# A change to a kernel

A Trainium2 kernel in Tile. Each change is traced through the code before it is run; then its result is given, and at the end why.

## The inputs

From the reference program:

~~~python
kernel_name = 'mk_gnn_resnorm_d1_gnn_r16_466f2a'
~~~

The reference program's inputs, by name, type and shape:

~~~text
x: float32 [3125, 128]
src: int32 [100000]
dst: int32 [100000]
edge_type_5: int32 [100000]
L0_gnn_W_Q: float32 [5, 8, 128, 16]
L0_gnn_W_K: float32 [5, 8, 128, 16]
L0_gnn_W_V: float32 [5, 8, 128, 16]
L0_gnn_attn_bias: float32 [5, 8]
L0_gnn_out_proj_w: float32 [128, 128]
L0_gnn_out_proj_b: float32 [128]
L0_gnn_ln_gamma: float32 [128]
L0_gnn_ln_beta: float32 [128]
~~~

## The kernel

This version passes the check below. Parts that the changes do not touch are left out, as marked.

~~~python
import math
from contextlib import ExitStack
import concourse.bass as bass
import concourse.tile as tile
from concourse import mybir
from concourse._compat import with_exitstack
from concourse.masks import make_identity
F32 = mybir.dt.float32
BF16 = mybir.dt.bfloat16
I32 = mybir.dt.int32
AF = mybir.ActivationFunctionType
ALU = mybir.AluOpType
AX = mybir.AxisListType
PSUM = bass.MemoryType.PSUM
DRAM = bass.MemoryType.DRAM
P = 128
N = 3125
NT = 25
NP = NT * P
R = 5
HEADS = 8
HD = 16
H = 128
E = 100000
C = 782
EP = P * C
NROW = R * NP
QW = H + HEADS
KVW = 2 * H
SW = H + 2 * HEADS
J = 34
NG = C // J
LN_EPS = 1e-5
NEWTON = 0.5 ** (1.0 / 3.0)
BIG = 1e30
NEG4 = -4e9
GE = 512
T = GE // P
NGR = -(-E // GE)
HG = 99
HR = NGR - HG
G3 = 3
STEPS = [NGR % G3] + [G3] * (NGR // G3)
NST = len(STEPS)
G0 = [sum(STEPS[:k]) for k in range(NST + 1)]
AT = [(k, i) for k in range(NST) for i in range(STEPS[k])]
WN = 25
WR = WN * R
RH = 3
QN = 8
QR = QN * R
NTILE = -(-E // P)
LANES = R * HEADS
L3 = G3 * LANES
SEG = 64
WIDE = GE + 2 * SEG
MW = WIDE + 1
PADS = GE - SEG - (E - (NGR - 1) * GE) + (2 * HG - NGR) * (GE - SEG)
PW = H + HEADS
FAR = 4000
KVB = 4
KVA = 3
EARLY0 = 2
EARLY = 63
# ... lines 65 to 71 stand in the diff
TB = T * G3 + 1
SHUT = -(2.0 ** 126)
@with_exitstack
def gnn_kernel(
    ctx: ExitStack,
    tc: tile.TileContext,
    x: bass.AP,
    src: bass.AP,
    dst: bass.AP,
    edge_type: bass.AP,
    w_q: bass.AP,
    w_k: bass.AP,
    w_v: bass.AP,
    attn_bias: bass.AP,
    out_w: bass.AP,
    out_b: bass.AP,
    gamma: bass.AP,
    beta: bass.AP,
    out: bass.AP,
):
    nc = tc.nc
    flag = ctx.enter_context(tc.tile_pool(name="flag", bufs=1))
    n_bad_i = flag.tile([1, 1], I32, name="n_bad_i")
    with tc.manual_schedule():
        windowed_path(
            tc, n_bad_i, x, src, dst, edge_type, w_q, w_k, w_v, attn_bias, out_w, out_b,
            gamma, beta, out,
        )
    n_bad = nc.values_load(n_bad_i[0:1, 0:1], min_val=0, max_val=1 << 22)
    with tc.If(n_bad > 0, label="general"):
        general_path(
            tc, x, src, dst, edge_type, w_q, w_k, w_v, attn_bias, out_w, out_b, gamma, beta, out
        )
assert G0[-1] == NGR
def slack(b):
    n = min(P * b, N)
    e = E * n / N
    return int(5.0 * max(e * (1 - e / E), 0.0) ** 0.5) + 16 if 0 < n < N else 0
def full_at(b):
    last = P * E // N * (b + 1) + slack(b + 1)
    return -(-min(E, last) // GE) - 1 if b < NT - 1 else NGR - 1
def tiles_of(g):
    return -(-min(GE, E - g * GE) // P)
def block_of(g):
    return min(
        b for b in range(NT)
        if b == NT - 1 or P * E // N * (b + 1) - slack(b + 1) >= min(E, (g + 1) * GE)
    )
def windowed_path(
    tc, n_bad_i, x, src, dst, edge_type, w_q, w_k, w_v, attn_bias, out_w, out_b, gamma, beta, out
):
    nc = tc.nc
    def behind(gather, other):
        if other is not None:
            tc.add_manual_dep(
                gather.ins,
                other.ins.name,
                mybir.DependencyInfo(mybir.DependencyClass.Sync, mybir.DependencyReason.DATA),
                reason="leave",
            )
    ctx = ExitStack()
    const = ctx.enter_context(tc.tile_pool(name="const", bufs=1))
    dram = ctx.enter_context(tc.tile_pool(name="dram", bufs=1, space=DRAM))
    kv_d = dram.tile([((NT - 1) * P + 64) * R, KVW], F32, name="kv_d")
    q_d = dram.tile([NP * R * 3, H], BF16, name="q_d")
    key_d = dram.tile([NGR, GE], BF16, name="key_d")
    msk_d = dram.tile([NGR, MW], BF16, name="msk_d")
    def keep(name, shape, dt=F32):
        return const.tile(shape, dt, name=name)
    idx = keep("idx", [P, T, NGR], I32)
    nkey = keep("nkey", [P, T, NGR])
    over = keep("over", [P, NGR, R])
    shut = keep("shut", [P, R, NT0], BF16)
    first = keep("first", [1, NGR], I32)
    first15 = keep("first15", [1, NGR * T], I32)
    oT = keep("oT", [P, N + WN])
    out_wT = keep("out_wT", [P, H])
    gamma_t = keep("gamma_t", [P, H])
    beta_t = keep("beta_t", [P, H])
    floor = keep("floor", [L3, 1])
# ... lines 152 to 162 left out
    load = pre.enter_context(tc.tile_pool(name="load", bufs=1))
    pps = pre.enter_context(tc.tile_pool(name="pps", bufs=1, space=PSUM))
    work = pre.enter_context(tc.tile_pool(name="work", bufs=2))
    zero = load.tile([P, GE], BF16, name="zero")
    nc.vector.memset(zero, 0.0)
    none = pps.tile([P, GE], F32, name="none", tag="pr", bufs=4)
# ... lines 169 to 172 left out
    ident = keep("ident", [P, P])
    make_identity(nc, ident)
# ... lines 175 to 178 left out
    at, step = T * G0[EARLY0 + 1] * P, T * G3 * P
# ... lines 180 to 207 left out
    def load_rows(name, a, pad):
        t = load.tile([HG, 2, GE], I32, name=name)
        nc.vector.memset(t[:, 1, :], pad)
        nc.sync.dma_start(t[:, 0, :], a[: HG * GE].rearrange("(g i) -> g i", i=GE))
        nc.sync.dma_start(
            t[: HR - 1, 1, :], a[HG * GE : (NGR - 1) * GE].rearrange("(g i) -> g i", i=GE)
        )
        return t
    def last_row(t, a):
        rest = E - (NGR - 1) * GE
        nc.sync.dma_start(
            t[HR - 1 : HR, 1, :rest], a[(NGR - 1) * GE :].rearrange("(g i) -> g i", g=1)
        )
    mid = SEG + 1
    dst_w = load.tile([HG, 2, mid + GE + SEG], I32, name="dst_w")
    nc.vector.memset(dst_w[:, 1, :], FAR)
    nc.vector.memset(dst_w[:, 0, :mid], -1)
    def rows_of(first, n):
        return bass.AP(
            tensor=dst.tensor, offset=dst.offset + first * GE - mid, ap=[[GE, n], [1, mid + GE + SEG]]
# ... lines 228 to 230 left out
    dst_r = dst_w[:, :, mid : mid + GE]
# ... lines 232 to 236 left out
    nc.sync.dma_start(
        dst_w[0:1, 0, mid:], dst[: GE + SEG].rearrange("(g i) -> g i", g=1)
    )
    rest = E - (NGR - 1) * GE
    nc.sync.dma_start(
        dst_w[HR - 1 : HR, 1, : mid + rest],
        dst[(NGR - 1) * GE - mid :].rearrange("(g i) -> g i", g=1),
# ... lines 244 to 260 left out
    lane = iota("lane", [[LANES, G3], [HEADS, R], [1, HEADS]], L3, mult=-1, pool=load)
# ... lines 262 to 287 left out
    def early_turned_up(name, t):
# ... lines 289 to 291 left out
        nc.tensor.transpose(es, f, ident[:EARLY, :EARLY])
        return es
    def early_types():
        nc.vector.tensor_scalar(
            nkx, early_turned_up("early_typ", early_typ), -float(P), row_of,
            op0=ALU.mult, op1=ALU.subtract,
# ... lines 298 to 302 left out
    def early_gather(n, leave=None):
        for _ in range(n):
            if not early_due:
                return
            e = early_due.pop(0)
# ... lines 308 to 317 left out
    def turn(b):
        tp = pps.tile([P, P], F32, name="tp", tag="tr", bufs=2)
        nc.tensor.transpose(tp, xn[:, b, :], ident)
# ... lines 321 to 325 left out
    for n, d0 in enumerate(range(0, HD, 4)):
# ... lines 327 to 329 left out
        for d in range(4):
            nc.tensor.transpose(
                wp[:, d].rearrange("h s r k -> h (s r k)"), wn[:, d0 + d :: HD],
                ident[: 2 * R * HEADS, : 2 * R * HEADS],
# ... lines 334 to 343 left out
    def query_weights(d0):
        wnq = held["wnq"]
        wp = pps.tile([P, 8, R, HEADS], F32, name="wpq", tag="wp", bufs=2)
        for d in range(8):
            nc.tensor.transpose(
                wp[:, d].rearrange("h r k -> h (r k)"), wnq[:, d0 + d :: HD],
                ident[: R * HEADS, : R * HEADS],
# ... lines 351 to 356 left out
    def begins():
        ends = load.tile([HG, 2, T + 1], F32, name="ends")
        nc.vector.tensor_copy(ends[:, :, :T], dst_r[:, :, ::P])
        nc.vector.tensor_copy(ends[:, :, T], dst_r[:, :, GE - 1])
        for s in range(2):
# ... lines 362 to 364 left out
            for t in range(T):
                nc.tensor.matmul(
                    rows[:, :, t], ends[:, s, t : t + 1], ident[:HG, :n], start=True, stop=True
                )
            nc.tensor.matmul(tails, ends[:, s, T:], ident[:HG, :n], start=True, stop=True)
# ... lines 370 to 377 left out
            if s:
                at = NTILE - 1 - HG * T
                nc.vector.tensor_copy(lrf[:, 0, NGR - 1 :], lr)
                nc.vector.tensor_tensor(
                    last, lrf[:, 0, NGR - 1 :],
                    rows.rearrange("o g t -> o (g t)")[:, at : at + 1], op=ALU.subtract,
# ... lines 384 to 390 left out
        nc.vector.tensor_tensor(
            gap[:, 1:], firsts[:, 1:], firsts[:, : NGR - 1], op=ALU.subtract
# ... lines 393 to 410 left out
    def weights_b():
        for i in range(G3):
            nc.sync.dma_start(
                floor[i * LANES : (i + 1) * LANES, :],
# ... lines 415 to 417 left out
    def project_weights():
        nc.vector.tensor_scalar(floor, floor, -4.0, NEG4, op0=ALU.mult, op1=ALU.add)
        nc.vector.tensor_tensor(lift, lift, beta_t[0:1, :], op=ALU.subtract)
        op_ = pps.tile([P, P], F32, name="op_", tag="tr", bufs=2)
        nc.tensor.transpose(op_, ow, ident)
# ... lines 423 to 461 left out
    kvrow = load.tile([HG, 2, GE], F32, name="kvrow")
    keyr = load.tile([HG, 2, GE], F32, name="keyr")
    near = load.tile([HG, 2, T], F32, name="near")
    typr = load.tile([HG, 2, GE], F32, name="typr")
    def keys_a():
# ... lines 467 to 469 left out
        for s in range(2):
            nc.vector.tensor_scalar(
                keyr[:, s, :], dst_r[:, s, :], basef[:, s : s + 1], float(R),
                op0=ALU.subtract, op1=ALU.mult,
# ... lines 474 to 479 left out
    def keys_b():
        nc.vector.tensor_tensor(keyr, keyr, typ_r, op=ALU.add)
        keyb = load.tile([HG, 2, GE], BF16, name="keyb")
        nc.vector.tensor_tensor(
# ... lines 484 to 486 left out
            op=ALU.subtract,
# ... lines 488 to 496 left out
    def masks_a():
        nc.vector.memset(msk[:, :, WIDE:], -BIG)
        nc.vector.tensor_tensor(
            msk[:, :, :WIDE], dst_w[:, :, :WIDE], dst_w[:, :, 1 : WIDE + 1], op=ALU.not_equal
        )
    def masks_b():
        nc.vector.tensor_scalar_mul(msk[:, :, :WIDE], msk[:, :, :WIDE], -BIG)
        to_rows(msk_d, msk)
    def along(a, s, put):
        ep = pps.tile([P, T, HG], F32, name="ep", tag="wp", bufs=2)
        for t in range(T):
            nc.tensor.transpose(ep[:, t, :], a[:, s, t * P : (t + 1) * P], ident[:HG, :HG])
# ... lines 509 to 514 left out
    def turn_types(s):
        ep = pps.tile([P, HG, T], F32, name="et", tag="wp", bufs=2)
        for t in range(T):
            nc.tensor.transpose(ep[:, :, t], typr[:, s, t * P : (t + 1) * P], ident[:HG, :HG])
# ... lines 519 to 528 left out
    srt = load.tile([HG, 2, GE], BF16, name="srt")
    def sorted_rows():
        nc.vector.tensor_tensor(
            srt[:, :, : GE - 1], dst_r[:, :, : GE - 1], dst_r[:, :, 1:], op=ALU.is_gt
        )
    def count_rows():
        nc.vector.tensor_reduce(vio[:HG, 0:1], srt[:, :, : GE - 1], AX.XY, ALU.add)
    def short_rows():
        nc.vector.tensor_tensor(
            srt[:, :, : GE - SEG], dst_r[:, :, : GE - SEG], dst_r[:, :, SEG:], op=ALU.is_equal
        )
    def count_short():
        nc.vector.tensor_reduce(vio[:HG, 1:2], srt[:, :, : GE - SEG], AX.XY, ALU.add)
    def wide_ends():
        nc.vector.tensor_tensor(lrf[:, 1, :], lrf[:, 0, :], frf, op=ALU.subtract)
# ... lines 544 to 559 left out
    def short_tiles():
        spans = load.tile([HG, 2, T], F32, name="spans")
        nc.vector.tensor_tensor(
            spans, dst_r[:, :, P - 1 :: P], dst_r[:, :, ::P], op=ALU.subtract
# ... lines 564 to 578 left out
    def types(s, rs):
        def run():
# ... lines 581 to 584 left out
        return run
# ... lines 586 to 588 left out
    side = {
# ... lines 590 to 618 left out
    live = {}
    def groups(k):
        return range(G0[k], G0[k + 1]) if 0 <= k < NST else ()
    def starts(table, a, b, engine):
        _, at = nc.values_load_multi_w_load_instructions(
            table[0:1, a:b],
            engines=[engine],
            min_val=0,
            max_val=(N - 1) * (R * 3 if table is first15 else 1),
            skip_runtime_bounds_check_because="destinations are nodes",
# ... lines 629 to 636 left out
    def spot(k):
        n = (B0[k + 1] - B0[k]) * P
        hot = ahead.tile([3 * QR, TB * P], BF16, name="hot", bufs=1)
        kt = live.pop(("kt", k))
# ... lines 641 to 658 left out
    def turned_q(b):
        tp = pps.tile([P, P], F32, name="tp", tag="tr", bufs=2)
        nc.tensor.transpose(tp, xn[:, b, :], ident)
# ... lines 662 to 670 left out
    def parts_q(b, c0, c1):
        pr, q3 = made["pr", b, c0], made["q3", b][:, c0:c1]
        nc.vector.tensor_tensor(pr, pr, q3[:, :, 0, :], op=ALU.subtract)
        nc.scalar.copy(q3[:, :, 1, :], pr)
        marks.append(
            nc.vector.tensor_tensor(q3[:, :, 2, :], pr, q3[:, :, 1, :], op=ALU.subtract)
        )
    for b in range(NT):
        if b + 2 < NT:
            xT[b + 2] = turn(b + 2)
        table(b, xT.pop(b))
        for f in side.get(b, ()):
# ... lines 683 to 710 left out
    ps = ctx.enter_context(tc.tile_pool(name="ps", bufs=1, space=PSUM))
    late = kv_tile("kv_late", KVB - KVA)
    mid = ps.tile([P, 4 * P], F32, name="mid")
    qe = ps.tile([P, T * G3, H], F32, name="qe")
    fin = ps.tile([P, 4 * P], F32, name="fin")
    flow = ctx.enter_context(tc.tile_pool(name="flow", bufs=2))
    def place(k):
        at = k % KVB
# ... lines 719 to 732 left out
    tiles = [
        [
            q for q in range(T * G0[k], min(T * G0[k + 1], NTILE))
            if q > T * G0[k] or k - 1 not in early_at
        ]
        for k in range(NST)
# ... lines 739 to 750 left out
                leave,
            )
            issued.append(q)
    def point(k, j, leave):
        at = k + (j + 1) / POINTS
        at += KV_LEAD - (KV_LEAD - KV_LOW) * min(max(at / (NST - 3), 0.0), 1.0)
        whole = min(int(at), NST)
        n = sum(len(t) for t in tiles[:whole])
        if whole < NST:
            n += int((at - whole) * len(tiles[whole]) + 1e-6)
        gather(leave, n - len(issued))
    def turn_q(b):
        tp = mid[:, 3 * P :]
        nc.tensor.transpose(tp, xn[:, b, :], ident)
        live["tp", b] = tp
    def turned(b):
        live["xT", b] = xT = flow.tile([P, P], F32, name="xTq", bufs=1)
        nc.scalar.copy(xT, live.pop(("tp", b)))
    def queries(b, c0, c1):
        if c0 == 0:
            live["q3", b] = flow.tile([P, R, 3, H], BF16, name="q3", bufs=2)
        pr = fin[:, : (c1 - c0) * H].rearrange("p (c h) -> p c h", h=H)
        nc.tensor.matmul(pr, live["xT", b], wq[:, c0:c1, :], start=True, stop=True)
        live["pr", b, c0] = pr, live["q3", b][:, c0:c1], c1 - c0
    def first_part(b, c0):
        pr, q3, n = live["pr", b, c0]
        nc.scalar.copy(q3[:, :, 0, :], pr)
    def remainder(b, c0):
        pr, q3, n = live.pop(("pr", b, c0))
        nc.vector.tensor_tensor(pr, pr, q3[:, :, 0, :], op=ALU.subtract)
        live["rem", b, c0] = pr, q3
    def second_part(b, c0):
        rem, q3 = live["rem", b, c0]
        nc.scalar.copy(q3[:, :, 1, :], rem)
    def third_part(b, c0):
        rem, q3 = live.pop(("rem", b, c0))
        nc.vector.tensor_tensor(q3[:, :, 2, :], rem, q3[:, :, 1, :], op=ALU.subtract)
    def store_q(b):
        live.pop(("xT", b))
        store_rows(b, live.pop(("q3", b)))
    def fetch_masks(k):
        n = len(groups(k))
        live["mk", k] = mk = flow.tile([L3, MW], BF16, name="mk", bufs=2)
        rows = msk_d[G0[k] : G0[k] + n]
        nc.sync.dma_start(
            mk[: n * LANES, :],
            bass.AP(tensor=rows.tensor, offset=rows.offset, ap=[[MW, n], [0, LANES], [1, MW]]),
        )
    def spread_q(k):
        hot, qw = live.pop(("hot", k)), live.pop(("qw", k))
        n = B0[k + 1] - B0[k]
        dest = [qe[:, j, :] for j in range(min(n, T * G3))]
        if k == 0:
            live["qe0"] = qe0 = fin[:, :H]
            dest = [qe0] + dest
        for j in range(n):
            spread = nc.tensor.matmul(
                dest[j], hot[:, j * P : (j + 1) * P], qw[:, j, :], start=True, stop=True
            )
        return spread
    def heads(a):
        return a.rearrange("p g (k d) -> p g k d", d=HD)
    def products(k):
        a, b = B0[k], B0[k + 1]
        if k == 0:
            ((kv, c0, c1),) = runs(0, 1)
            nc.vector.tensor_tensor(
                kv[:, c0, :H], kv[:, c0, :H], live.pop("qe0"), op=ALU.mult
            )
            a = 1
        n = 0
        for kv, c0, c1 in runs(a, b):
            m = n + c1 - c0
            made = nc.vector.tensor_tensor(
                kv[:, c0:c1, :H], kv[:, c0:c1, :H], qe[:, n:m], op=ALU.mult
            )
            n = m
        return made
    def lanes_of(k):
        if ("lx", k) not in live:
# ... lines 831 to 836 stand in the diff
            a,
            lg[:, :, None, :].to_broadcast([P, n, R, HEADS]).rearrange(
                "p (g u) r k -> p g u r k", g=m
            ),
            shut[:, :, q0 : q0 + n].rearrange("p r n -> p n r")[:, :, :, None].to_broadcast(
                [P, n, R, HEADS]
            ).rearrange("p (g u) r k -> p g u r k", g=m),
            op=ALU.add,
        )
    def logits(k):
        n = len(groups(k))
        lx = lanes_of(k)
        live["lt", k] = ps.tile([P, T * GE // 2], F32, name="lt")
        into = lx.rearrange("p (u j) r k -> p j u r k", u=T)
        a, m = max(B0[k], 1), B0[k + 1] - max(B0[k], 1)
        if k == 0:
            l0 = spare[:, T * G3 :]
            ((kv, c0, c1),) = runs(0, 1)
            nc.vector.tensor_reduce(l0, heads(kv[:, c0:c1, :H]), AX.X, ALU.add)
            closed(into[:, 0:1, T - 1 :], l0, 0)
            nc.vector.memset(lx[P - SEG :, (T - 2) * (G3 + 1)], 0.0)
        lg = spare[:, :m]
        n = 0
        for kv, c0, c1 in runs(a, B0[k + 1]):
            made = nc.vector.tensor_reduce(
                lg[:, n : n + c1 - c0], heads(kv[:, c0:c1, :H]), AX.X, ALU.add
            )
            n += c1 - c0
        live["lg", k] = lg
        return made
    def closed_lanes(k):
        n, lg, lx = len(groups(k)), live.pop(("lg", k)), live["lx", k]
        into = lx.rearrange("p (u j) r k -> p j u r k", u=T)
        a, m = max(B0[k], 1), lg.shape[1]
        if m == T * n:
            closed(into[:, 1 : n + 1], lg, a)
        else:
            closed(into[:, 1:n], lg[:, : T * (n - 1)], a)
            closed(into[:, n : n + 1, : T - 1], lg[:, T * (n - 1) :], a + T * (n - 1))
            nc.vector.memset(lx[:SEG, (T - 1) * (G3 + 1) + n], 0.0)
    def pass_on(k):
        n = len(groups(k))
        if k + 1 < NST:
            lanes_of(k + 1)
            new, old = (
                live["lx", j].rearrange("p (u j) r k -> p u j (r k)", u=T)[:, T - 2 :]
                for j in (k + 1, k)
# ... lines 884 to 902 stand in the diff
        nc.scalar.activation(at, wide_at, AF.Abs, bias=nkx[:, e : e + 1], scale=1.0)
        nc.scalar.activation(at, at, AF.Relu, bias=1.0, scale=-1.0)
    def early_turn(k, lt):
        e, at = early_at[k], live.pop("diag")
        for c0, c1 in ((0, GE), (GE, R * P)):
            nc.tensor.matmul(lt[:, c0:c1], xg[:, e, :], at[:, c0:c1], start=True, stop=True)
        live["xr"] = flow.tile([P, R * P], F32, name="xr", bufs=1)
    def early_turned(lt):
        nc.scalar.copy(live["xr"], lt[:, : R * P])
    def early_rows(k):
        xr = live.pop("xr")
        live["rows"] = rows = mid[:, P : 3 * P]
        for r in range(R):
            nc.tensor.matmul(
                rows, xr[:, r * P : (r + 1) * P], wkv[:, r].rearrange("h s c -> h (s c)"),
                start=(r == 0), stop=(r == R - 1),
            )
# ... lines 920 to 943 stand in the diff
        ls = live["ls", k]
        nc.scalar.activation(ls[:n], ls[:n], AF.Exp, scale=-0.25)
    def turn_exps(k):
        n = len(groups(k))
        ls = live.pop(("ls", k))
        ex = mid[:, : T * n * HEADS].rearrange("p (t k) -> p t k", k=HEADS)
        for t in range(T):
            nc.tensor.matmul(
                ex.rearrange("p (i t) k -> p t i k", t=T)[:, t],
                ls[: n * LANES, t * P : (t + 1) * P],
                gather_heads[: n * LANES, :n], start=True, stop=True,
            )
        live["ex", k] = ex
    def weights(k):
        n = T * len(groups(k))
        live["wv", k] = wv = flow.tile([P, T * G3, PW], F32, name="wv")
        return nc.scalar.copy(wv[:, :n, H:], live["ex", k])
    def weigh(k, g0=0, g1=None):
        a, b = T * g0, T * (len(groups(k)) if g1 is None else g1)
        wv, ex = live["wv", k], live["ex", k]
        kv, at = place(k)
        return nc.vector.tensor_tensor(
            heads(wv[:, a:b, :H]), heads(kv[:, at + a : at + b, H:]),
            ex[:, a:b, :, None].to_broadcast([P, b - a, HEADS, HD]), op=ALU.mult,
        )
    def places(g):
        k, i = AT[g]
        if k == NST - 1:
            at = end_slot()[:, i * T * WR :][:, : T * WR].rearrange("p (t w) -> p t w", t=T)
        else:
            at = flow.tile([P, T, WR], F32, name="at", bufs=5)
        n = tiles_of(g)
        for t in range(n):
            nc.scalar.activation(
                at[:, t, :], row_at[:, :WR], AF.Abs, bias=nkey[:, t, g : g + 1], scale=1.0
            )
        live["at", g] = at
        return nc.scalar.activation(at[:, :n], at[:, :n], AF.Relu, bias=1.0, scale=-1.0)
    def sums(g):
        k, i = AT[g]
        pp = total(k)[:, i]
        at, wv = live.pop(("at", g)), live["wv", k]
        end = tiles_of(g) - 1
        for t in range(end + 1):
            if g and t == end:
                last, j = AT[g - 1]
                nc.tensor.matmul(
                    pp[:R], over[:, g, :],
                    live["wv", last][:, T * j + T - 1, :],
                    start=False, stop=False,
                )
            nc.tensor.matmul(
                pp[:WR], at[:, t, :], wv[:, T * i + t, :], start=(t == 0), stop=(t == end)
            )
        if i == 0:
            live.pop(("wv", k - 1), None)
    def both(k):
        if ("both", k) not in live:
            live["both", k] = ps.tile([P, G3 * (PW + HEADS + WN)], F32, name="both")
        return live["both", k]
    def total(k):
        return both(k)[:, : G3 * PW].rearrange("p (g c) -> p g c", g=G3)
    def norm(k):
        n, pp = len(groups(k)), total(k)
        tot = live["both", k][:, G3 * PW : G3 * (PW + HEADS)].rearrange("p (g c) -> p g c", g=G3)[:WR, :n]
        begun = nc.vector.tensor_scalar_add(tot, pp[:WR, :n, H:PW], 1e-12)
        den = flow.tile([WR, G3, HEADS], F32, name="den", bufs=1)[:, :n]
        nc.vector.reciprocal(den, tot)
        o5 = flow.tile([WR, G3, H], F32, name="o5", bufs=1)
        ended = nc.vector.tensor_tensor(
            o5[:, :n].rearrange("p g (k d) -> p g k d", d=HD),
            pp[:WR, :n, :H].rearrange("p g (k d) -> p g k d", d=HD),
            den[:, :, :, None].to_broadcast([WR, n, HEADS, HD]),
            op=ALU.mult,
        )
        live["o5", k] = o5
        live.pop(("both", k))
        return begun, ended
    def relations(k, room):
        o5 = live.pop(("o5", k))
        live["nodes", k] = nodes = room[:, : G3 * WN].rearrange("p (g w) -> p g w", g=G3)
        for i, g in enumerate(groups(k)):
# ... lines 1026 to 1030 left out
        kv, at = place(NST - 4)
# ... lines 1032 to 1051 left out
    def pair():
        return flow.tile([P, 2, nc.vector.BN_AGGR_DIM], F32, name="mv", bufs=4)
    def moments(mv, h, n):
        stats = flow.tile([P, nc.vector.BN_STATS_DIM], F32, name="stats")
# ... lines 1056 to 1064 left out
    def residual(b):
# ... lines 1066 to 1069 left out
        h = flow.tile([P, H], F32, name="h", bufs=1)
        nc.vector.tensor_tensor(h[:n], live.pop(("pj", b))[:n], xb[:n], op=ALU.add)
        moments(live["mv", b][:, 0, :], h[:n], n)
        live["h", b] = h
    def roots(b, c0=0, c1=2, last=False):
        sd = flow.tile([P, 2], F32, name="sd")
# ... lines 1076 to 1086 left out
    def norms(b):
        sd, c0, c1, last = live.pop(("sd", b))
        mv = live["mv", b]
        near = flow.tile([P, 2], F32, name="near")[:, c0:c1]
# ... lines 1091 to 1101 left out
        if b < NT and c0 == 0:
            n = min(P, N - b * P)
            h = live.pop(("h", b))
            nc.vector.scalar_tensor_tensor(
                h[:n], h[:n], mv[:n, 0, 0:1], gamma_t[:n], op0=ALU.subtract, op1=ALU.mult
            )
            y = flow.tile([P, H], F32, name="y")
# ... lines 1109 to 1117 left out
        if b and c1 == 2:
            n = min(P, N - (b - 1) * P)
            z = flow.tile([P, H], F32, name="z")
            nc.vector.tensor_scalar(
                z[:n], live.pop(("y", b - 1))[:n], mv[:n, 1, 0:1], sd[:n, 1:2],
                op0=ALU.subtract, op1=ALU.mult,
            )
            live["z", b - 1] = z
    def store_z(b):
        n = min(P, N - b * P)
        z = live.pop(("z", b))
        m = n // 16 * 16
        nc.sync.dma_start(out[b * P : b * P + m, :], z[:m, :])
        if m < n:
            nc.scalar.dma_start(out[b * P + m : b * P + n, :], z[m:n, :])
    done_at = {b: AT[full_at(b)][0] + 2 for b in range(NT)}
    for b in range(1, NT):
        done_at[b] = max(done_at[b], done_at[b - 1] + 2)
    begun = max(b for b in range(NT) if done_at[b] < NST)
    block_at = {k: b for b, k in done_at.items() if b < begun}
    q_from = {}
    for b in range(first_q, NT):
        q = T * min(g for g in range(NGR) if min(block_of(g) + 1, NT - 1) >= b)
        q_from[b] = max(k for k in range(NST) if B0[k] <= q) - 6
    for b in range(NT - 2, first_q - 1, -1):
        q_from[b] = min(q_from[b], q_from[b + 1] - 2)
    assert q_from[first_q] >= 0
    q_at = {k: b for b, k in q_from.items()}
    gather(n=len(tiles[0]))
    assert len(marks) >= len(tiles[1]) + len(tiles[2])
    for leave in marks[: len(tiles[1]) + len(tiles[2])]:
        gather(leave)
    fetch_rows(0)
    fetch_rows(1)
    fetch_masks(0)
    fetch_masks(1)
    spread_q(0)
    spot(1)
    fetch_keys(2)
    fetch_rows(2)
    def take(k):
        if k + 2 < NST:
            fetch_masks(k + 2)
        if k + 3 < NST:
            fetch_keys(k + 3)
            fetch_rows(k + 3)
    def half(k):
        if k - 1 in q_at:
            return q_at[k - 1], 0, RH
        return (q_at[k - 2], RH, R) if k - 2 in q_at else (None, 0, 0)
    weighted = None
    for k in range(NST):
        new, old = k >= 1, k >= 2
        q0, (q, c0, c1), (q1, d0, _) = q_at.get(k), half(k), half(k - 1)
        done, rooted = block_at.get(k), block_at.get(k - 1)
        place_g, sum_g = list(groups(k - 1)), list(groups(k - 1))
        def place_next():
            return places(place_g.pop(0)) if place_g else None
        def sum_next():
            if sum_g:
                sums(sum_g.pop(0))
        soon, near = k + 2 in early_at, k + 1 in early_at
        if q1 is not None:
            second_part(q1, d0)
        if near:
            early_turned(lt)
        place_next()
        if near:
            early_rows(k + 1)
            early_keep(k + 1)
        if soon:
            early_places(k + 2)
        if k == NST - 2:
            places(G0[k + 1])
        elif k == NST - 1:
            place_next()
            place_g.append(G0[k] + 1)
        point(k - 1, 6, products(k))
        point(k - 1, 7, weighted)
        point(k - 1, 8, logits(k))
        closed_lanes(k)
        turn_logits(k)
        kept = None
        if q1 is not None:
            third_part(q1, d0)
            if d0:
                store_q(q1)
        if old:
            for j, leave in enumerate(norm(k - 2)):
# ... lines 1207 to 1212 stand in the diff
        point(k, 1, kept)
        pass_on(k)
        place_next()
        if k == NST - 1:
            place_next()
        sum_next()
        if q is not None:
            queries(q, c0, c1)
            first_part(q, c0)
        for j, leave in enumerate(scans(k)):
            point(k, 2 + j, leave)
        if k == done_at[begun]:
            project(begun)
        if done is not None:
            project(done)
        sum_next()
        lt = live["lt", k]
        less_max(k)
        exps(k)
        if q0 is not None:
            turn_q(q0)
            turned(q0)
        placed = place_next() if k < NST - 1 else None
        if k == NST - 1:
            places(G0[k] + 2)
        if k + 2 < NST:
            point(k, 4, spot(k + 2))
        point(k, 5, placed)
        if done is not None:
            shifted(done)
            residual(done)
        if k == NST - 1:
            for b in range(NT - len(ends), NT):
                lifted(b)
            for b in range(begun, NT):
                shifted(b)
            residual(begun)
        turn_exps(k)
        if soon:
            early_turn(k + 2, lt)
        sum_next()
        if q is not None:
            remainder(q, c0)
        if rooted is not None:
            norms(rooted)
        if done is not None:
            roots(done)
        weighted = weights(k) if k < NST - 1 else None
        take(k)
        if k == NST - 2:
            load_lift()
        if rooted:
            store_z(rooted - 1)
    k = NST - 1
    rest = [begun, begun + 1, begun + 2]
    g = list(groups(k))
    assert rest[-1] == NT - 1 and done_at[begun - 1] < k - 1 and done_at[begun] < k
    assert full_at(rest[1]) < G0[k] and len(g) == G3
    room = qe.rearrange("p n h -> p (n h)")
    live["both", k] = room[:, : G3 * (PW + HEADS + WN)]
    weights(k)
    roots(begun, last=True)
    for i in range(G3):
        weigh(k, i, i + 1)
    norm(k - 1)
    sums(g[0])
    relations(k - 1, room[:, GE:])
    by_node(k - 1)
    norms(begun)
    store_z(begun - 1)
    tc.mark_branch_hint_location(
        "general", "LikelyTaken",
        engines=[
            mybir.EngineType.SP, mybir.EngineType.Activation, mybir.EngineType.DVE,
            mybir.EngineType.PE, mybir.EngineType.Pool,
        ],
    )
    sums(g[1])
    project(rest[1])
    residual(rest[1])
# ... lines 1293 to 1295 left out
    relations(k, room[:, 2 * GE :])
# ... lines 1297 to 1325 left out
):
    nc = tc.nc
    const = ctx.enter_context(tc.tile_pool(name="const", bufs=1))
    dram = ctx.enter_context(tc.tile_pool(name="dram", bufs=1, space=DRAM))
    ps = ctx.enter_context(tc.tile_pool(name="ps", bufs=1, space=PSUM))
# ... lines 1331 to 1342 left out
    load = load_ctx.enter_context(tc.tile_pool(name="load", bufs=1))
# ... lines 1344 to 1360 left out
    ident = const.tile([P, P], F32, name="ident")
    make_identity(nc, ident)
# ... lines 1363 to 1376 left out
    before = const.tile([P, P], F32, name="before")
    nc.vector.tensor_scalar(before, step_i, 0.0, None, op0=ALU.is_gt)
# ... lines 1379 to 1405 left out
    run = load.tile([P, C], F32, name="run")
# ... lines 1407 to 1409 left out
    def rank_by_digit(n_values):
# ... lines 1411 to 1413 left out
        with tc.For_i(0, n_values, 1):
            nc.vector.tensor_scalar(here, digit, value, None, op0=ALU.is_equal)
            nc.vector.tensor_tensor_scan(run, ones_c, here, 0.0, op0=ALU.mult, op1=ALU.add)
            both = ps.tile([P, 2], F32, name="small", tag="small", bufs=2)
            nc.tensor.matmul(both[:, 0:1], before, run[:, C - 1 : C], start=True, stop=True)
            nc.tensor.matmul(both[:, 1:2], ones, run[:, C - 1 : C], start=True, stop=True)
            nc.vector.tensor_tensor(off, so_far, both[:, 0:1], op=ALU.add)
            nc.vector.scalar_tensor_tensor(run, run, off, here, op0=ALU.add, op1=ALU.mult)
            nc.vector.tensor_tensor(pos, pos, run, op=ALU.add)
# ... lines 1423 to 1441 left out
    def transposed(in_, name):
        t = ps.tile([P, P], F32, name=name, tag="tr", bufs=2)
        nc.tensor.transpose(t, in_, ident)
        return t
    out_wT = const.tile([P, H], F32, name="out_wT")
    with tc.tile_pool(name="proj", bufs=2) as proj:
# ... lines 1448 to 1484 left out
    with tc.tile_pool(name="hist", bufs=2) as hist:
# ... lines 1486 to 1528 left out
    nc.vector.tensor_scalar_mul(reset, reset, -BIG)
    trail = const.tile([P, SW], F32, name="trail")
    state_rows = states[:EP].rearrange("(p c) w -> p c w", c=C)
    with tc.tile_pool(name="flow", bufs=2) as flow:
        old = None
        for g in range(NG):
            j0 = g * J
            q = flow.tile([P, J, QW], F32, name="q")
            kv = flow.tile([P, J, KVW], F32, name="kv")
# ... lines 1538 to 1547 left out
            st = flow.tile([P, J, SW], F32, name="st")
# ... lines 1549 to 1552 left out
            lg = flow.tile([P, J, HEADS], F32, name="lg")
# ... lines 1554 to 1567 left out
            ex = flow.tile([P, 2, J, HEADS], F32, name="ex")
            nc.vector.tensor_tensor(ex[:, 1], lg, m, op=ALU.subtract)
            if old is None:
                nc.vector.memset(ex[:, 0, 0, :], 0.0)
            else:
                nc.vector.tensor_tensor(
                    ex[:, 0, 0, :], old[:, J - 1, H + HEADS :], m[:, 0, :], op=ALU.subtract
                )
            nc.vector.tensor_tensor(ex[:, 0, 1:, :], m[:, :-1, :], m[:, 1:, :], op=ALU.subtract)
# ... lines 1577 to 1605 left out
    with tc.tile_pool(name="carry", bufs=1) as carry:
# ... lines 1607 to 1610 left out
        same = carry.tile([P, P], F32, name="same")
# ... lines 1612 to 1620 left out
        nc.vector.tensor_scalar(
            shut, transposed(same, "same_t"), 1.0, BIG, op0=ALU.subtract, op1=ALU.mult
# ... lines 1623 to 1631 left out
        for k in range(HEADS):
            row = transposed(cm[:, k : k + 1].to_broadcast([P, P]), "cm_row")
            nc.vector.tensor_scalar(
                part[:, k, :], row, tm[:, k : k + 1], 0.0, op0=ALU.subtract, op1=ALU.max
# ... lines 1636 to 1663 left out
        nc.vector.tensor_tensor(f[:, 0, :], got[:, H + HEADS :], nm, op=ALU.subtract)
        nc.vector.tensor_tensor(f[:, 1, :], cm, nm, op=ALU.subtract)
        nc.scalar.activation(f, f, AF.Exp, scale=0.25)
        add = carry.tile([P, H + HEADS], F32, name="add")
# ... lines 1668 to 1684 left out
    with tc.tile_pool(name="node", bufs=3) as node:
        def normed(y, h):
# ... lines 1687 to 1693 left out
            nc.vector.tensor_scalar(y, h, mv[:, 0:1], sd, op0=ALU.subtract, op1=ALU.mult)
# ... lines 1695 to 1764 left out
~~~

## The check

Each version is built for the chip and then run in the instruction-level simulator with its race detector on. The run must end, and the outputs must be finite and agree with the reference within bounds. A version can fail by a data race, a semaphore race, a deadlock, NaN or inf, wrong values, a read of memory that it has not written, or a refusal by the build. The simulator fills memory that was never written with NaN and refuses most reads of bytes that still belong to an earlier tile. Tile gives a tile its slot at its first write; tiles of one tag take their slots in the order in which the code first writes them, while other ready work may be reordered; a deadlock over slots is found when the kernel is built.

## Change 1, to the kernel above

~~~diff
--- before.py
+++ after.py
@@ -65,7 +65,7 @@
 LEAD = 15
 POINTS = 11
 KV_LEAD = 3.0
-KV_LOW = 2.0
+KV_LOW = 2.2
 FIRST = 3
 NT0 = NGR * T
 B0 = [0] + [T * g + 1 for g in G0[1:-1]] + [NT0]
@@ -831,6 +831,7 @@
             live["lx", k] = flow.tile([P, T * (G3 + 1), R, HEADS], F32, name="lx", bufs=2)
         return live["lx", k]
     spare = qe[:, 2 * T, : (T * G3 + 1) * HEADS].rearrange("p (t k) -> p t k", k=HEADS)
+    halo = [qe[:, 2 * T + 1, s * SEG : (s + 1) * SEG] for s in range(2)]
     def closed(a, lg, q0):
         n, m = lg.shape[1], a.shape[1]
         nc.vector.tensor_tensor(
@@ -884,19 +885,19 @@
             )
             nc.scalar.copy(new[:, :, 0], old[:, :, n])
         del live["lx", k]
-    def turned_lanes(k, c, p, w, t, j):
+    def turned_lanes(k, into, p, w, t, j):
         n = len(groups(k))
         j += (t + T - 1) % T * (G3 + 1)
         nc.tensor.transpose(
-            live["lt", k][: n * LANES, c : c + w],
+            into[: n * LANES, :w],
             live["lx", k][p : p + w, j : j + n].rearrange("p g r k -> p (g r k)"),
             ident[p : p + w, p : p + w],
         )
     def turn_logits(k):
+        turned_lanes(k, halo[0], P - SEG, SEG, T - 1, 0)
         for t in range(T):
-            turned_lanes(k, 2 * SEG + t * P, 0, P, t, 1 if t else 0)
-        turned_lanes(k, SEG, P - SEG, SEG, T - 1, 0)
-        turned_lanes(k, 2 * SEG + GE, 0, SEG, 0, 1)
+            turned_lanes(k, live["lt", k][:, t * P :], 0, P, t, 1 if t else 0)
+        turned_lanes(k, halo[1], 0, SEG, 0, 1)
     def early_places(k):
         e = early_at[k]
         live["diag"] = at = flow.tile([P, R * P], F32, name="diag", bufs=1)
@@ -920,24 +921,36 @@
     def early_keep(k):
         ((kv, c0, _),) = runs(B0[k + 1] - 1, B0[k + 1])
         nc.scalar.copy(kv[:, c0, :], live.pop("rows"))
+    def sides(k):
+        n = len(groups(k)) * LANES
+        mk = live["mk", k]
+        live["side", k] = side = flow.tile([L3, 2, SEG], F32, name="side", bufs=1)
+        nc.vector.tensor_tensor_scan(
+            side[:n, 0], mk[:n, :SEG], halo[0][:n], -BIG, op0=ALU.add, op1=ALU.max
+        )
+        nc.vector.tensor_tensor_scan(
+            side[:n, 1, ::-1], mk[:n, WIDE : WIDE - SEG : -1], halo[1][:n, ::-1], -BIG,
+            op0=ALU.add, op1=ALU.max,
+        )
     def scans(k):
         n = len(groups(k)) * LANES
-        mk, lt = live.pop(("mk", k)), live["lt", k][:n, SEG : SEG + WIDE]
-        live["run", k] = run = flow.tile([L3, WIDE], F32, name="run", bufs=1)
+        mk, side = live.pop(("mk", k)), live.pop(("side", k))
+        lt, run = live["lt", k][:n, :GE], live["lt", k][:n, GE : 2 * GE]
+        live["most", k] = most = flow.tile([L3, GE], F32, name="most", bufs=1)
         there = nc.vector.tensor_tensor_scan(
-            run[:n], mk[:n, :WIDE], lt, -BIG, op0=ALU.add, op1=ALU.max
+            run, mk[:n, SEG : SEG + GE], lt, side[:n, 0, SEG - 1 :], op0=ALU.add, op1=ALU.max
         )
         back = nc.vector.tensor_tensor_scan(
-            run[:n, ::-1], mk[:n, WIDE:0:-1], run[:n, ::-1], -BIG, op0=ALU.add, op1=ALU.max
+            most[:n, ::-1], mk[:n, SEG + GE : SEG : -1], run[:, ::-1], side[:n, 1, :1],
+            op0=ALU.add, op1=ALU.max,
         )
         return there, back
     def less_max(k):
         n = len(groups(k)) * LANES
-        lt, run = live.pop(("lt", k)), live.pop(("run", k))
+        lt, most = live.pop(("lt", k)), live.pop(("most", k))
         live["ls", k] = ls = flow.tile([L3, GE], F32, name="ls", bufs=1)
         nc.vector.scalar_tensor_tensor(
-            ls[:n], run[:n, SEG : SEG + GE], floor[:n], lt[:n, 2 * SEG : 2 * SEG + GE],
-            op0=ALU.max, op1=ALU.subtract,
+            ls[:n], most[:n], floor[:n], lt[:n, :GE], op0=ALU.max, op1=ALU.subtract
         )
     def exps(k):
         n = len(groups(k)) * LANES
@@ -1207,6 +1220,7 @@
                 point(k - 1, 9 + j, leave)
             relations(k - 2, fin[:, 3 * P :])
             by_node(k - 2)
+        sides(k)
         if k + 1 < NST:
             kept = spread_q(k + 1)
         point(k, 0, weigh(k - 1) if new else kept)
~~~

### Trace

1. The hunks in order.
- `KV_LOW` 2.0 to 2.2: alters the gather pacing in `point`, so the `kv` slots.
- New `halo`: two PSUM views `qe[:, 9, 0:64]` and `qe[:, 9, 64:128]`.
- `turned_lanes` takes a destination; the halo transposes go to `halo`, the four main ones to `lt[:, t*128:]`.
- New `sides`: two VectorE scans of 64 columns from `halo` into SBUF tile `side`.
- `scans`: `run` moves to PSUM `lt[:, 512:1024]`; new SBUF tile `most`; initial values come from `side`.
- `less_max` reads `most` and `lt[:n, :GE]`.
- `sides(k)` is called before `spread_q(k + 1)`.

2. Constants. T = 4, NGR = 196, STEPS = [1] + [3]*65, NST = 66, LANES = 40, L3 = 120, WIDE = 640, MW = 641. PSUM per partition: `mid` 2 KiB, `qe` 12×128×4 = 6144 B (3 banks), `fin` 1 bank, `lt` 1024×4 = 4096 B (2 banks), `both` 3×169×4 = 2028 B (1 bank). Total 8, unchanged by the diff. Row 9 of `qe` starts at byte 4608; rows 8 to 11 form the third bank, so `halo` shares a bank with `spare` (row 8). In SBUF `run` (2560 B) leaves, `most` (2048 B) and `side` (512 B) arrive: net zero.

3. Does `halo` overwrite live `qe` data? Per trip the order is `products(k)` (reads `qe[:, n:m]`, row 9 included for k ≥ 1), `logits(k)` (writes row 8), `closed_lanes(k)`, `turn_logits(k)` (writes row 9), `sides(k)` (reads row 9), `spread_q(k + 1)` (rewrites rows 0 to 11). Trip 0: `spread_q(0)` has n = B0[1] = 5, so it writes `qe0` and rows 0 to 3; row 9 is first written by the transposes. Trip 65: no spread; after the loop `room` reuses `qe`, with `relations(k, room[:, 2 * GE :])` over this bank, after `sides(65)`. All are traced accesses of one tile, and `sides(k)` stands ahead of the spread that replaces its input.

4. Do the two halo transposes come from different row tiles into one bank? `halo[0]` reads `lx[64:128]` with `ident[64:128, 64:128]`; `halo[1]` reads `lx[0:64]` with `ident[0:64, 0:64]`. The Trainium skill, page "PSUM — Partial Sum Buffer", states that different row tiles may not access one bank at the same time and that software must keep them apart. Before the change they went to `lt` columns 64 to 127 (bank 0) and 640 to 703 (bank 1). Now both land in the third bank of `qe`, partitions 0 to 119.

5. What separates them? The code now issues `halo[0]` first, then four full 128-row transposes, then `halo[1]`, under `tc.manual_schedule()`. The Trainium skill, page "TensorE: Matmul & The Clock Gate", states that matmuls start and end in program order and that concurrency comes from tiles in distinct row groups. A 128-row transpose occupies every row group, so it cannot stream beside either halo tile, and `halo[1]` starts after four of them. The old code issued the two back to back; the reordering is what keeps them apart. On the chip this closes. Whether the race detector accepts intervening full-array instructions as order, the Trainium skill does not say.

6. `halo[1]` and `spread_q(k + 1)`: the spread uses `hot` with 3×QR = 120 partitions and writes row 9 only after the VectorE read in `sides`, a cross-engine dependency. `halo[0]` follows the VectorE reads of row 8 and row 9 in the same bank. Each matmul there has `start=True, stop=True`, so cleared written-bits harm nothing.

7. Content mapping. Old view: `lt[SEG : SEG + WIDE]`, position p: 0 to 63 left halo, 64 to 575 main, 576 to 639 right halo. New: `halo[0]`, `lt[:, 0:512]`, `halo[1]`, with the same (p, w, t, j) arguments. `into[: n * LANES, :w]` for t = 3 is columns 384 to 511, inside bank 0.

8. Forward scan. Old: state = max(mk[p] + state, L[p]) from p = 0. New: `side[:n, 0]` covers p = 0 to 63 with `mk[:n, :SEG]`; `side[:n, 0, SEG - 1 :]` is the state at p = 63; the main scan uses `mk[:n, SEG : SEG + GE]`, p = 64 to 575. Identical on the main part.

9. Backward scan. Old pairs position p with mk[p+1], starting at p = 639 with mk[640]. New: `mk[:n, WIDE : WIDE - SEG : -1]` is 640 down to 577, 64 values, paired with p = 639 to 576; the last output lands in `side[:n, 1, 0]`, which `side[:n, 1, :1]` reads. The main scan uses `mk[576 : 64 : -1]`, 576 to 65, for p = 575 to 64. One difference: the halo is scanned over raw logits, not forward maxima. The extra terms were earlier members of the same segment; at p = 575 those are already inside `run[575]` if mk[576] = 0, and are cut by −BIG otherwise. The segment maximum is the same.

10. Who writes before each read? `side[:n]` both halves by `sides(k)`, with n = 40 at trip 0 and 120 later, matching the transposed partitions. `run` is fully written by `there` before `back`. `most[:n]` is written by `back`, read by `less_max`. `live["mk", k]` is read in `sides` and popped later in `scans`. `side` and `most` with `bufs=1` are released within the trip, so no slot cycle forms.

11. Operand legality. Each scan has one PSUM tensor input; writes to `run` are fp32; `less_max` has `most` and `floor` in SBUF and `lt` in PSUM. All start at partition 0. New in these scans are a reversed PSUM read, a PSUM scan output and an SBUF `[n, 1]` initial value. The Trainium skill, page "VectorE: DVE Perf Modes", speaks of a pointer scalar on `tensor_tensor_scan`, so that form exists.

12. `early_turn(k + 2, lt)` writes `lt[:, 0:512]` and `lt[:, 512:640]` after `back` and `less_max` have read them; bank 1 now holds `run`, dead by then. The next trip's `lt` waits for `early_turned`.

13. `KV_LOW`. The lead is 3 − 0.8×min(at/63, 1), never above 3.0, the value already used at trip 0. At trip 30, j = 5: at = 30.55, lead 2.61 against 2.52. In trip 63, `point(62, 10)` gives 63 + 2.2 = 65.2 and `point(63, 5)` gives 65.75, so step 65 is gathered earlier into place 65 % 4 = 1, last read by `weigh(61)` in trip 62. In general, step k + 3 is touched only from `point(k, 0)`, traced after `weigh(k - 1)`. The bodies of `place` and `gather`, and the `end_slot` lines, are left out.

14. Weighing. The scans are equivalent, every new read has a writer, and space is unchanged. The riskiest new access is the pair of 64-row transposes into one `qe` bank, closed by the loop of four full transposes between `halo[0]` and `halo[1]`. If that is not accepted, a bank conflict comes first; a refusal of a new scan operand or a pacing clash ranks below. The forecast is a pass.

Verdict before the run: it passes the check (chance of passing: 72 in 100).

### Result

The version failed with a data race.

~~~text
PsumBankConflict: PSUM bank conflict (core 0): PE WRITE(qe_1108) and the earlier PE WRITE(qe_1108) both use PSUM bank 3, partitions 0-31, and nothing orders them: the earlier instruction is PE instruction #214 and engine PE is only synchronized with PE instructions through #213. PSUM collision: two Tensor Engine matmuls from different row tiles (stationary operands at SBUF partitions 64 and 0, tiling mode 64x128) write the same PSUM bank quadrant (partitions 0-39 and 0-39) without ordering. The PE array runs different row tiles of one tiling mode concurrently; on trn2 this is NRT error 1004 (PSUM_COLLISION) at 4 or more fp32 columns per matmul and silently wrong sums at 1-2 columns.
Prior Instruction I-1324 :  PE Matmult wait:S[DVE_49]>=194 out=[dt.float32@qe_1108_set+1152:[[1536, 40], [1, 64]]] in=[dt.float32@ident_106_set+8256:[[128, 64], [1, 64]], dt.float32@lx_1316_set+41280:[[640, 64], [1, 40]]] start_tensor_calc=True stop_tensor_calc=True is_transpose=True tile_size=(64, 64) tile_position=(64, 0) 
Current Instruction I-1329 :  PE Matmult out=[dt.float32@qe_1108_set+1216:[[1536, 40], [1, 64]]] in=[dt.float32@ident_106_set:[[128, 64], [1, 64]], dt.float32@lx_1316_set+520:[[640, 64], [1, 40]]] start_tensor_calc=True stop_tensor_calc=True is_transpose=True tile_size=(64, 64) tile_position=(0, 0)  update:S[PE_49]+=6
~~~

## Trying a fix

Step 4 names this pair: I-1324, rows 64 on, and I-1329, rows 0 on, both write `qe` bank 3. Step 5's full transposes supply no wait; PE is synchronized only through #213, before #214. Separate banks are needed; `qe` row 5 is free until `spread_q(k + 1)`.

~~~diff
--- before.py
+++ after.py
@@ -832,5 +832,5 @@
         return live["lx", k]
     spare = qe[:, 2 * T, : (T * G3 + 1) * HEADS].rearrange("p (t k) -> p t k", k=HEADS)
-    halo = [qe[:, 2 * T + 1, s * SEG : (s + 1) * SEG] for s in range(2)]
+    halo = [qe[:, (2 - s) * T + 1, :SEG] for s in range(2)]
     def closed(a, lg, q0):
         n, m = lg.shape[1], a.shape[1]
~~~

`halo[0]` stays in row 9, the third bank of `qe`, and `halo[1]` moves to row 5, the second bank, so the two row tiles never share a bank. Row 5 was read by `products(k)` earlier and is rewritten by the spread only after `sides(k)`. No space is added. The remaining risks are a second fault hidden behind this one, in the new scan operands or the `KV_LOW` pacing, and the end of the loop, where `room` reuses `qe`. A pass is likely. Chance of passing: 83 in 100.

The patched version passed the check.

The run confirms that separate banks for the two halo tiles clear the reported pair and expose no second fault; it was not run on a chip. The patch cures the fault and keeps every part of the change. "Row 5 was read by `products(k)` earlier" is false at trip 0, which reads only rows 0 to 3 of `qe`. "Separate banks are needed" is stricter than the rule, which also allows one bank when a wait orders the two transposes.

## Why change 1 failed

The page that step 4 cites gives the rule: different row tiles may not access one bank together, and software must synchronize them. The passing kernel issued the same two 64-row transposes into separate banks of `lt` (columns 64-127 and 640-703). Harm on a chip is unsettled: whether the four full-array transposes in between keep the pair apart there was not tried.

The trace in hindsight. Step 4 found the exact pair and the rule. Step 5 dismissed it with "On the chip this closes", which took intervening full-array instructions for synchronization. `turn_logits` issues six transposes on one queue, and no semaphore wait makes the last wait for the first. Step 5 is right that the old code issued the two back to back, but its next clause, "the reordering is what keeps them apart", does not hold under the check, which does not count issue order between row tiles. In the old code the separate banks kept the pair apart. Step 5 left the detector's view open, yet step 14 counted the access as closed.

Step 13's bound holds: `point(k - 1, 10, ...)` runs only for k of 2 and above, where the lead is below 3.0, so it stays short of k + 3.

To carry over. When a change moves the PSUM destination of matmuls or transposes whose operands start at different partitions (here 64 and 0, 64 rows each), compute the bank of each output. If two row tiles of one tiling mode share a bank and quadrant, other matmuls or transposes between them do not by themselves satisfy this check; look for separate banks, full 128-row operands, or a wait or an explicit drain that orders the second after the first.
